# A change to a kernel

A Trainium2 kernel in raw Bass. Each change is traced through the code before it is run; then its result is given, and at the end why.

## The inputs

From the reference program:

~~~python
kernel_name = 'mk_rec_standalone_d1_rec_r8_69d5db'
_drawn_inputs = setup_inputs
def setup_inputs(seed: int=0):
    np.random.seed(seed)
    _w = jnp.asarray
    def _rec_inputs():
        import jax
        import jax.numpy as jnp
        _rk = jax.random.key(seed)
        r_target_item = -9.80646e-05 + 1.00041 * jax.random.normal(jax.random.fold_in(_rk, 1), (2048, 64), jnp.float32)
        r_history_sequence = -9.97791e-05 + 0.999858 * jax.random.normal(jax.random.fold_in(_rk, 2), (2048, 200, 64), jnp.float32)
        r_mask = jax.random.randint(jax.random.fold_in(_rk, 3), (2048, 1, 200), 0, 2, jnp.int32)
        return (r_target_item, r_history_sequence, r_mask)
    r_target_item, r_history_sequence, r_mask = _rec_inputs()
    def _L0_rec_setup():
        import jax, jax.numpy as jnp
        import numpy as np
        INPUT_DIM = 64
        ATTN_DIM = 128
        SCALE = ATTN_DIM ** 0.5
        key = jax.random.key(seed)
        k1, k2, k3, k4, k5, k6, k7 = jax.random.split(key, 7)
        B, L = (1024, 200)
        target_item = jax.random.normal(k1, (B, INPUT_DIM), dtype=jnp.float32)
        history_sequence = jax.random.normal(k2, (B, L, INPUT_DIM), dtype=jnp.float32)
        mask = jax.random.randint(k3, (B, 1, L), 0, 2, dtype=jnp.int32)
        s = 1.0 / np.sqrt(INPUT_DIM)
        W_q = jax.random.normal(k4, (INPUT_DIM, ATTN_DIM), dtype=jnp.float32) * s
        W_k = jax.random.normal(k5, (INPUT_DIM, ATTN_DIM), dtype=jnp.float32) * s
        W_v = jax.random.normal(k6, (INPUT_DIM, ATTN_DIM), dtype=jnp.float32) * s
        W_o = jax.random.normal(k7, (ATTN_DIM, INPUT_DIM), dtype=jnp.float32) * (1.0 / np.sqrt(ATTN_DIM))
        return {'target_item': target_item, 'history_sequence': history_sequence, 'mask': mask, 'W_q': W_q, 'W_k': W_k, 'W_v': W_v, 'W_o': W_o}
    _L0_rec_all = _L0_rec_setup()
    _L0_rec_in = {k: v for k, v in _L0_rec_all.items() if k in ('W_q', 'W_k', 'W_v', 'W_o')}
    del _L0_rec_all
    return {'r_target_item': r_target_item, 'r_history_sequence': r_history_sequence, 'r_mask': r_mask, 'L0_rec_W_q': _L0_rec_in['W_q'], 'L0_rec_W_k': _L0_rec_in['W_k'], 'L0_rec_W_v': _L0_rec_in['W_v'], 'L0_rec_W_o': _L0_rec_in['W_o']}
def setup_inputs(seed=0):
    import zlib
    import numpy as np
    out = dict(_drawn_inputs(seed))
    spreads = {}
    factors = {}
    for name, (base, spread) in spreads.items():
        noise = np.random.default_rng([zlib.crc32(name.encode()), seed]).standard_normal(out[name].shape)
        drawn = base * np.exp(spread * noise) if base else spread * noise
        out[name] = jnp.asarray(drawn.astype(out[name].dtype))
    for name, factor in factors.items():
        out[name] = (out[name] * factor).astype(out[name].dtype)
    return out
~~~

## The kernel

This version passes the check below.

~~~python
from contextlib import ExitStack
import concourse.bass as bass
from concourse import mybir
F32 = mybir.dt.float32
I32 = mybir.dt.int32
ALU = mybir.AluOpType
ACT = mybir.ActivationFunctionType
AX_X = mybir.AxisListType.X
P = 128
B, L, D, A = 2048, 200, 64, 128
SCALE = float(A) ** 0.5
BLOCKS = B // P
DIRECT = BLOCKS // 4
WINDOWS = BLOCKS - DIRECT
TILES, STEPS, PAIRS, PAR = 4, 4, 4, 2
TP = STEPS * PAIRS
L0, L1, LR = 128, 64, 8
COLS = P // TILES
CHUNKS = WINDOWS * STEPS
CHUNK = -(-L * DIRECT // CHUNKS)
BLOCK_CHUNKS = CHUNKS // DIRECT
assert CHUNK * BLOCK_CHUNKS >= L
LOAD_BEHIND = 1
WEIGH_BEHIND = 1
CUTS = ((0, L0), (2 * L0, L1), (2 * (L0 + L1), LR))
C_ID, C_SELS, C_SELC, C_SELD, C_SELE, C_SEL1, C_SELR, C_END = 0, 128, 130, 138, 146, 148, 212, 244
ACT_ORDER = [(f"F{f}", s) for s in range(STEPS) for f in (0, 1, 4, 2, 3)] + [("FR", STEPS - 1)]
ACT_FILLS = [(name, s, k % 2) for k, (name, s) in enumerate(ACT_ORDER)]
DVE_FILLS = [("F5", 0, 0), ("F5", 1, 1), ("F5", 2, 0), ("F5", 3, 0), ("CT", 3, 1), ("OUT", 3, 1)]
EARLY_F5 = 2
ACT_N, DVE_N = len(ACT_FILLS), len(DVE_FILLS)
def attention_kernel(nc, target, target_t, history, direct, mask, direct_mask, weights, consts, out):
    with ExitStack() as ctx:
        def sb(name, shape, dt=F32):
            return ctx.enter_context(nc.sbuf_tensor(name, shape, dt))
        def bank(name):
            return ctx.enter_context(nc.psum_tensor(name, [P, 512], F32))
        def sem(name):
            return ctx.enter_context(nc.semaphore(name))
        hist = sb("hist", [P, STEPS, TILES, 2, 2 * L])
        h0 = sb("h0", [P, STEPS, TILES, PAIRS * P])
        h1 = sb("h1", [P, TILES, STEPS, 2 * P])
        hr = sb("hr", [P, TILES, P])
        rest = sb("rest", [P, TILES, TP, LR])
        g_all = sb("g_all", [P, WINDOWS * P])
        g_cols = sb("g_cols", [P, TILES, STEPS, 2, COLS])
        tgt = sb("tgt", [P, BLOCKS, D])
        tgt_t = sb("tgt_t", [D, B])
        msk = sb("msk", [P, L], I32)
        const = sb("const", [P, C_END])
        w0 = sb("w0", [P, TILES, STEPS, COLS])
        w1 = sb("w1", [P, 2, TILES, COLS])
        wr = sb("wr", [P, TILES, COLS])
        msk_own = sb("msk_own", [P, 2 * L])
        masked = sb("masked", [P, 2 * L])
        att = sb("att", [P, 3 * P])
        picked = sb("picked", [P, 18, D])
        csum = sb("csum", [P, P])
        csum_t = sb("csum_t", [D, P])
        dhist = sb("dhist", [P, STEPS, CHUNK, D])
        dmask = sb("dmask", [P, WINDOWS, STEPS * CHUNK], I32)
        dg = sb("dg", [P, WINDOWS + 1, D])
        dg_now = sb("dg_now", [P, 2, D])
        by_g = sb("by_g", [P, 2, CHUNK, D])
        by_a = sb("by_a", [P, 2, CHUNK, D])
        dscore = sb("dscore", [P, CHUNK])
        dmasked = sb("dmasked", [P, CHUNK])
        datt = sb("datt", [P, 2, CHUNK])
        parts = sb("parts", [P, WINDOWS, STEPS, D])
        dsum = sb("dsum", [P, DIRECT, D])
        dsum_t = sb("dsum_t", [D, DIRECT, P])
        w_s = sb("w_s", [A, 4, D])
        warm = sb("warm", [P, 1])
        m_score = sb("m_score", [D, 2, D])
        m_out = sb("m_out", [D, D])
        ps_score, ps_c0, ps_c1, ps_misc = bank("ps_score"), bank("ps_c0"), bank("ps_c1"), bank("ps_misc")
        ba = [bank("ba0"), bank("ba1")]
        bd = [bank("bd0"), bank("bd1")]
        ps_at = ps_misc[:, 0:3 * P]
        ps_cr = ps_misc[:, 3 * P:4 * P]
        ident = const[:, C_ID:C_ID + P]
        loaded = [[sem(f"hist_loaded{s}{half}") for half in range(2)] for s in range(STEPS)]
        weights_loaded, tgt_t_loaded, const_loaded = sem("weights_loaded"), sem("tgt_t_loaded"), sem("const_loaded")
        tgt_loaded, msk_loaded = sem("tgt_loaded"), sem("msk_loaded")
        out_stored = sem("out_stored")
        zeroed = sem("zeroed")
        prep_pe, prep_done = sem("prep_pe"), sem("prep_done")
        g_placed = sem("g_placed")
        rest_copied = sem("rest_copied")
        scored = sem("scored")
        msk_placed, masked_done, att_ready = sem("msk_placed"), sem("masked_done"), sem("att_ready")
        at_done = sem("at_done")
        weights_placed = sem("weights_placed")
        ctx_done, ctx_read = sem("ctx_done"), sem("ctx_read")
        csum_ready = sem("csum_ready")
        dloaded = [sem(f"direct_loaded{s}") for s in range(STEPS)]
        dmask_loaded, dg_set = sem("dmask_loaded"), sem("dg_set")
        by_g_done, dscored, dmasked_done, datt_done = sem("by_g_done"), sem("dscored"), sem("dmasked_done"), sem("datt_done")
        by_a_done, part_done, dsum_done = sem("by_a_done"), sem("part_done"), sem("dsum_done")
        ctx_late_done = sem("ctx_late_done")
        dsum_turned, dsum_copied, dproduct_done = sem("dsum_turned"), sem("dsum_copied"), sem("dproduct_done")
        direct_done, window_done = sem("direct_done"), sem("window_done")
        act_filled, act_emptied = sem("act_filled"), sem("act_emptied")
        dve_filled, dve_emptied = sem("dve_filled"), sem("dve_emptied")
        def index(fills, name, s):
            return next(i for i, x in enumerate(fills) if x[0] == name and x[1] == s)
        def back(w, s, n):
            if s < n:
                w, s = w - 1, s + STEPS
            return None if isinstance(w, int) and w < 0 else (w, s - n)
        def ge(eng, s, value):
            if not isinstance(value, int) or value > 0:
                eng.wait_ge(s, value)
        block = ctx.enter_context(nc.Block())
        @block.sync
        def _(sp):
            def value(x):
                return x if isinstance(x, int) else sp.snap(x)
            def load(block, s, half):
                sp.dma_start(hist[:, s, 2 * half:2 * half + 2].rearrange("p t q l -> p (t q l)"),
                             history[bass.ds(block, 1), half].rearrange("o p n -> (o p) n")).then_inc(loaded[s][half], 16)
            def load_direct(block, s):
                sp.dma_start(dhist[:, s].rearrange("p l d -> p (l d)"),
                             direct[bass.ds(block, 1)].rearrange("o p n -> (o p) n")).then_inc(dloaded[s], 16)
            def load_mask(row):
                sp.dma_start(msk[:], mask[bass.ds(row, P), :]).then_inc(msk_loaded, 16)
            def load_target(first, end):
                sp.dma_start(tgt[:, first:end].rearrange("p w d -> p (w d)"), target[:, first * D:end * D]).then_inc(tgt_loaded, 16)
            def store(first, end):
                sp.dma_start(out[:, first * D:end * D], tgt[:, first:end].rearrange("p w d -> p (w d)")).then_inc(out_stored, 16)
            def window(w):
                last = w - 1
                for s in range(STEPS):
                    if s == STEPS - 1:
                        row, placed = value(w * P), value(w)
                        sp.wait_ge(msk_placed, placed)
                        load_mask(row)
                    block = value(w * STEPS + s)
                    filled = value(last * ACT_N + index(ACT_FILLS, "F4", s) + 1)
                    sp.wait_ge(act_filled, filled)
                    load(block, s, 0)
                    if s < EARLY_F5:
                        filled = value(last * DVE_N + index(DVE_FILLS, "F5", s) + 1)
                        sp.wait_ge(dve_filled, filled)
                    else:
                        filled = value(last * ACT_N + index(ACT_FILLS, "F3", s) + 1)
                        sp.wait_ge(act_filled, filled)
                    load(block, s, 1)
                    direct_beside(w, s)
            def direct_beside(w, s):
                if back(w, s, LOAD_BEHIND) is None:
                    return
                w, s = back(w, s, LOAD_BEHIND)
                block = value(w * STEPS + s)
                if not isinstance(w, int) or w > 0:
                    taken = value((w - 1) * STEPS + s + 1)
                    sp.wait_ge(by_a_done, taken)
                load_direct(block, s)
            sp.dma_start(w_s[:].rearrange("a k d -> a (k d)"), weights).then_inc(weights_loaded, 16)
            sp.dma_start(tgt_t[:], target_t).then_inc(tgt_t_loaded, 16)
            sp.dma_start(const[:], consts).then_inc(const_loaded, 16)
            for s in range(STEPS):
                load(s, s, 0)
                load(s, s, 1)
                if s == 0:
                    load_mask(0)
                direct_beside(0, s)
            sp.dma_start(dmask[:].rearrange("p w l -> p (w l)"), direct_mask).then_inc(dmask_loaded, 16)
            load_target(0, WINDOWS)
            window(1)
            with sp.Fori(2, WINDOWS) as w:
                window(w)
            for s in range(LOAD_BEHIND):
                direct_beside(WINDOWS, s)
            load_target(WINDOWS, BLOCKS)
            sp.wait_ge(dve_emptied, (WINDOWS - 1) * DVE_N + index(DVE_FILLS, "OUT", STEPS - 1) + 1)
            store(0, WINDOWS - 1)
            sp.wait_ge(direct_done, 1)
            store(WINDOWS, BLOCKS)
            sp.wait_ge(window_done, 1)
            store(WINDOWS - 1, WINDOWS)
            sp.wait_ge(out_stored, 16 * 3)
        @block.gpsimd
        def _(pool):
            nc.gpsimd.memset(g_cols[:], 0.0).then_inc(zeroed, 1)
            nc.gpsimd.memset(w0[:], 0.0).then_inc(zeroed, 1)
            def times_g(w, s):
                n, b = w * STEPS + s, s % 2
                pool.wait_ge(dloaded[s], (w + 1) * 16)
                ge(pool, dscored, n - 1)
                pool.wait_ge(dg_set, w * 2 + b + 1)
                nc.gpsimd.tensor_tensor(by_g[:, b], dhist[:, s], dg_now[:, b].rearrange("p (o d) -> p o d", o=1).broadcast_to([P, CHUNK, D]),
                                        ALU.mult).then_inc(by_g_done, 1)
            def times_a(w, s):
                n, b = w * STEPS + s, s % 2
                pool.wait_ge(datt_done, n + 1)
                ge(pool, part_done, n - 1)
                nc.gpsimd.tensor_tensor(by_a[:, b], dhist[:, s], datt[:, b].rearrange("p (l o) -> p l o", o=1).broadcast_to([P, CHUNK, D]),
                                        ALU.mult).then_inc(by_a_done, 1)
            for s in range(STEPS):
                times_g(0, s)
                if s > 0:
                    times_a(0, s - 1)
            with pool.Fori(1, WINDOWS) as w:
                for s in range(STEPS):
                    times_g(w, s)
                    if s > 0:
                        times_a(w, s - 1)
                    else:
                        times_a(w - 1, STEPS - 1)
            times_a(WINDOWS - 1, STEPS - 1)
        @block.scalar
        def _(act):
            def place_g(w, first, end):
                us = slice(2 * first, 2 * end)
                for par in range(PAR):
                    rows = slice(par * D, (par + 1) * D)
                    if isinstance(w, int):
                        src = g_all[rows, w * P:(w + 1) * P]
                    else:
                        src = g_all[rows, bass.ds(w * P, P)]
                    src = src.rearrange("p (t u i r) -> p t u i r", t=TILES, u=STEPS * 2, i=2)[:, :, us, :, par]
                    flat = g_cols[rows].rearrange("p t s q c -> p t (s q c)")
                    dst = bass.AP(flat.tensor, flat.offset + par + us.start * (COLS + 4),
                                  [flat.ap[0], [STEPS * 2 * COLS, TILES], [COLS + 4, us.stop - us.start], [2, 2]])
                    last = nc.scalar.copy(dst, src)
                last.then_inc(g_placed, 1)
            def place_mask(w):
                act.wait_ge(msk_loaded, (w + 1) * 16)
                ge(act, masked_done, w)
                at = 0
                for cut, n in CUTS:
                    for i in range(2):
                        last = nc.scalar.activation(msk_own[:, cut + i * n:cut + (i + 1) * n], msk[:, at:at + n], ACT.Copy,
                                                    scale=const[:, C_SELS + i:C_SELS + i + 1])
                    at += n
                last.then_inc(msk_placed, 1)
            def copy_rest(w, s):
                for half in range(2):
                    act.wait_ge(loaded[s][half], (w + 1) * 16)
                if s == 0:
                    ge(act, act_filled, w * ACT_N)
                nc.scalar.copy(rest[:, :, s * PAIRS:(s + 1) * PAIRS, :].rearrange("p t (q i) l -> p t q (i l)", i=2),
                               hist[:, s, :, :, 2 * (L0 + L1):2 * L]).then_inc(rest_copied, 1)
            def window(w, more):
                k = 0
                for name, s, b in ACT_FILLS:
                    k += 1
                    act.wait_ge(act_filled, w * ACT_N + k)
                    if name == "F4":
                        dst = h1[:, 0:2, s, :]
                        src = ba[b][:].rearrange("p (t n) -> p t n", t=2)
                    elif name == "FR":
                        dst, src = hr[:].rearrange("p t n -> p (t n)"), ba[b][:]
                    else:
                        dst = h0[:, s, int(name[1]), :]
                        src = ba[b][:]
                    nc.scalar.copy(dst, src).then_inc(act_emptied, 1)
                    if name == "F3" and s < STEPS - 1:
                        copy_rest(w, s + 1)
                    if name == "F3" and s == 1:
                        place_mask(w)
                    if name == "F3" and s == 2 and more:
                        place_g(w + 1, 0, 2)
                    if name == "FR" and more:
                        copy_rest(w + 1, 0)
                        place_g(w + 1, 2, STEPS)
            act.wait_ge(zeroed, 2)
            nc.scalar.copy(warm[:], w0[:, 0, 0, 0:1])
            act.wait_ge(prep_done, 2)
            place_g(0, 0, 2)
            place_g(0, 2, STEPS)
            act.wait_ge(const_loaded, 16)
            act.wait_ge(prep_done, 5)
            copy_rest(0, 0)
            window(0, True)
            with act.Fori(1, WINDOWS - 1) as w:
                window(w, True)
            window(WINDOWS - 1, False)
            act.wait_ge(csum_ready, WINDOWS)
            for at, n, ps, c, done, count in ((8, 8, ps_c1[:], C_SELD, ctx_late_done, 1), (16, 2, ps_cr, C_SELE, ctx_late_done, 2),
                                              (0, 8, ps_c0[:], C_SELC, ctx_done, WINDOWS)):
                act.wait_ge(done, count)
                for k in range(n):
                    op = nc.scalar.activation(picked[:, at + k, :], ps[:, k * D:(k + 1) * D], ACT.Copy, scale=const[:, c + k:c + k + 1])
                op.then_inc(ctx_read, 1)
            act.wait_ge(dsum_turned, 1)
            nc.scalar.copy(dsum_t[:].rearrange("p k n -> p (k n)"), bd[0][0:D, :]).then_inc(dsum_copied, 1)
        @block.vector
        def _(dve):
            dve.wait_ge(zeroed, 2)
            dve.wait_ge(prep_pe, 1)
            nc.vector.tensor_scalar(m_score[:], ba[1][0:D, 0:D].rearrange("p (o d) -> p o d", o=1).broadcast_to([D, 2, D]),
                                    1.0 / SCALE, None, ALU.mult)
            nc.vector.tensor_copy(m_out[:], ba[1][0:D, D:2 * D]).then_inc(prep_done, 1)
            dve.wait_ge(prep_pe, 2)
            nc.vector.tensor_copy(g_all[:, 0:512], ba[0][:]).then_inc(prep_done, 1)
            dve.wait_ge(prep_pe, 3)
            nc.vector.memset(dg[:, WINDOWS], 0.0)
            nc.vector.tensor_copy(dg[:, 0:WINDOWS].rearrange("p (k r) d -> p k r d", k=DIRECT),
                                  ba[1][:, P:P + DIRECT * D].rearrange("p (k o d) -> p k o d", k=DIRECT, o=1)
                                  .broadcast_to([P, DIRECT, WINDOWS // DIRECT, D])).then_inc(prep_done, 1)
            for q in (1, 2):
                dve.wait_ge(prep_pe, 3 + q)
                nc.vector.tensor_copy(g_all[:, q * 512:(q + 1) * 512], bd[q - 1][:]).then_inc(prep_done, 1)
            dve.wait_ge(prep_done, 3)
            for b in range(2):
                nc.vector.tensor_copy(dg_now[:, b], dg[:, 0, :]).then_inc(dg_set, 1)
            def weigh(w, s):
                n, b = w * STEPS + s, s % 2
                dve.wait_ge(by_g_done, n + 1)
                if isinstance(w, int) and n == 0:
                    dve.wait_ge(dmask_loaded, 16)
                if s >= 2 and not (isinstance(w, int) and w == WINDOWS - 1):
                    g = dg[:, w + 1, :] if isinstance(w, int) else dg[:, bass.ds(w + 1, 1), :].rearrange("p o d -> p (o d)")
                    nc.vector.tensor_scalar(dg_now[:, b], g, 1.0, None, ALU.mult).then_inc(dg_set, 1)
                nc.vector.tensor_reduce(dscore[:], by_g[:, b], AX_X, ALU.add).then_inc(dscored, 1)
                dve.wait_ge(dscored, n + 1)
                m = dmask[:, w, s * CHUNK:(s + 1) * CHUNK] if isinstance(w, int) else \
                    dmask[:, bass.ds(w, 1), s * CHUNK:(s + 1) * CHUNK].rearrange("p o l -> p (o l)")
                nc.vector.tensor_tensor(dmasked[:], dscore[:], m, ALU.mult).then_inc(dmasked_done, 1)
                dve.wait_ge(dmasked_done, n + 1)
                ge(dve, by_a_done, n - 1)
                nc.vector.tensor_scalar(datt[:, b], dmasked[:], 0.0, None, ALU.max).then_inc(datt_done, 1)
            def add_up(w, s):
                n, b = w * STEPS + s, s % 2
                dve.wait_ge(by_a_done, n + 1)
                dst = parts[:, w, s, :] if isinstance(w, int) else parts[:, bass.ds(w, 1), s, :].rearrange("p o d -> p (o d)")
                nc.vector.tensor_reduce(dst, by_a[:, b].rearrange("p l d -> p d l"), AX_X, ALU.add).then_inc(part_done, 1)
            def weigh_behind(w, s):
                at = back(w, s, WEIGH_BEHIND)
                if at is not None:
                    weigh(*at)
            def add_up_behind(w, s):
                at = back(w, s, WEIGH_BEHIND + 1)
                if at is not None:
                    add_up(*at)
            def window(w, sums, final=False):
                base, fills = w * DVE_N, DVE_FILLS
                def empty(name, s):
                    i = index(fills, name, s)
                    b = fills[i][2]
                    dve.wait_ge(dve_filled, base + i + 1)
                    if name == "F5":
                        op = nc.vector.tensor_copy(h1[:, 2:4, s, :], bd[b][:].rearrange("p (t n) -> p t n", t=2))
                    elif name == "CT":
                        op = nc.vector.tensor_copy(csum_t[:], bd[b][0:D, 0:P])
                    op.then_inc(dve_emptied, 1)
                for s in range(STEPS - 1):
                    if final and s < 2:
                        for k in range(DIRECT - 1)[s::2]:
                            sum_block(k)
                    weigh_behind(w, s)
                    if s == STEPS - 2 and sums:
                        if final:
                            add_up_behind(w, s)
                        pick(w)
                        empty("F5", s)
                    else:
                        add_up_behind(w, s)
                        if final and s == 1:
                            dve.wait_ge(part_done, CHUNKS - STEPS)
                            nc.vector.tensor_reduce(dsum[:, DIRECT - 1, :], chunk_parts[:, :, (DIRECT - 1) * BLOCK_CHUNKS:CHUNKS - STEPS],
                                                    AX_X, ALU.add).then_inc(dsum_done, 1)
                        empty("F5", s)
                s = STEPS - 1
                dve.wait_ge(scored, w + 1)
                dve.wait_ge(msk_placed, w + 1)
                nc.vector.tensor_tensor(masked[:], ps_score[:, 0:2 * L], msk_own[:], ALU.mult).then_inc(masked_done, 1)
                dve.wait_ge(masked_done, w + 1)
                for k, (cut, n) in enumerate(CUTS):
                    a, b = (masked[:, cut + i * n:cut + (i + 1) * n].rearrange("p (o l) -> p o l", o=1).broadcast_to([P, P // n, n])
                            for i in range(2))
                    op = nc.vector.tensor_tensor(att[:, k * P:(k + 1) * P].rearrange("p (o l) -> p o l", l=n), a, b, ALU.add)
                op.then_inc(att_ready, 1)
                empty("F5", s)
                empty("CT", s)
                if sums and not final:
                    add_up_behind(w, s - 1)
                dve.wait_ge(at_done, w + 1)
                flat = w0[:].rearrange("p t s c -> p t (s c)")
                dst = bass.AP(flat.tensor, flat.offset, [flat.ap[0], [STEPS * COLS, TILES], [COLS + 8, STEPS], [1, 8]])
                nc.vector.tensor_scalar(dst, ps_at[:, 0:P].rearrange("p (t s k) -> p t s k", t=TILES, s=STEPS),
                                        0.0, None, ALU.max)
                for sp_ in range(2):
                    nc.vector.scalar_tensor_tensor(
                        out=w1[:, sp_], in0=ps_at[:, P:2 * P].rearrange("p (t c) -> p t c", t=TILES), scalar=0.0,
                        in1=const[:, C_SEL1 + sp_ * COLS:C_SEL1 + (sp_ + 1) * COLS].rearrange("p (o c) -> p o c", o=1).broadcast_to([P, TILES, COLS]),
                        op0=ALU.max, op1=ALU.mult)
                nc.vector.scalar_tensor_tensor(
                    out=wr[:], in0=ps_at[:, 2 * P:3 * P].rearrange("p (t c) -> p t c", t=TILES), scalar=0.0,
                    in1=const[:, C_SELR:C_SELR + COLS].rearrange("p (o c) -> p o c", o=1).broadcast_to([P, TILES, COLS]),
                    op0=ALU.max, op1=ALU.mult).then_inc(weights_placed, 1)
                weigh_behind(w, s)
                finish(w, base + index(fills, "OUT", s) + 1)
                if final:
                    weigh_behind(w + 1, 0)
                add_up_behind(w, s)
            def pick_part(part):
                at, n, ps, c = ((0, 8, ps_c0[:], C_SELC), (8, 8, ps_c1[:], C_SELD), (16, 2, ps_cr, C_SELE))[part]
                nc.vector.tensor_tensor(picked[:, at:at + n, :], ps.rearrange("p (k d) -> p k d", d=D),
                                        const[:, c:c + n].rearrange("p (k o) -> p k o", o=1).broadcast_to([P, n, D]),
                                        ALU.mult).then_inc(ctx_read, 1)
            chunk_parts = parts[:].rearrange("p w s d -> p d (w s)")
            def sum_block(k):
                dve.wait_ge(part_done, (k + 1) * BLOCK_CHUNKS)
                nc.vector.tensor_reduce(dsum[:, k, :], chunk_parts[:, :, k * BLOCK_CHUNKS:(k + 1) * BLOCK_CHUNKS],
                                        AX_X, ALU.add).then_inc(dsum_done, 1)
            def pick(w):
                dve.wait_ge(ctx_done, w)
                for part in range(3):
                    pick_part(part)
                dve.wait_ge(ctx_read, w * 3)
                nc.vector.tensor_reduce(csum[:, 0:D], picked[:].rearrange("p k d -> p d k"), AX_X, ALU.add).then_inc(csum_ready, 1)
            def finish(w, filled):
                dve.wait_ge(dve_filled, filled)
                if isinstance(w, int) and w == 0:
                    nc.vector.tensor_copy(picked[:, 0, :], bd[1][:, 0:D]).then_inc(dve_emptied, 1)
                    dve.wait_ge(tgt_loaded, 16)
                    return
                last = w - 1
                t = tgt[:, last, :] if isinstance(last, int) else tgt[:, bass.ds(last, 1), :].rearrange("p o d -> p (o d)")
                op = nc.vector.tensor_tensor(t, bd[1][:, 0:D], t, ALU.add)
                op.then_inc(dve_emptied, 1)
            nc.vector.memset(csum[:], 0.0).then_inc(csum_ready, 1)
            window(0, False)
            window(1, True)
            with dve.Fori(2, WINDOWS - 1) as w:
                window(w, True)
            window(WINDOWS - 1, True, final=True)
            add_up_behind(WINDOWS, 0)
            add_up(WINDOWS - 1, STEPS - 1)
            dve.wait_ge(ctx_read, WINDOWS * 3)
            nc.vector.tensor_reduce(csum[:, 0:D], picked[:].rearrange("p k d -> p d k"), AX_X, ALU.add).then_inc(csum_ready, 1)
            dve.wait_ge(tgt_loaded, 16 * 2)
            dve.wait_ge(dproduct_done, 1)
            nc.vector.tensor_tensor(tgt[:, WINDOWS:BLOCKS, :], bd[1][:, 0:DIRECT * D].rearrange("p (k d) -> p k d", d=D),
                                    tgt[:, WINDOWS:BLOCKS, :], ALU.add).then_inc(direct_done, 1)
            n = WINDOWS * DVE_N
            dve.wait_ge(dve_filled, n + 1)
            nc.vector.tensor_copy(csum_t[:], ba[0][0:D, 0:P]).then_inc(dve_emptied, 1)
            dve.wait_ge(dve_filled, n + 2)
            nc.vector.tensor_tensor(tgt[:, WINDOWS - 1, :], ba[1][:, 0:D], tgt[:, WINDOWS - 1, :], ALU.add).then_inc(window_done, 1)
        @block.tensor
        def _(pe):
            pe.wait_ge(weights_loaded, 16)
            nc.tensor.matmul(ba[1][0:D, 0:D], w_s[:, 0, :], w_s[:, 1, :], start=True, stop=True)
            nc.tensor.matmul(ba[1][0:D, D:2 * D], w_s[:, 2, :], w_s[:, 3, :], start=True, stop=True).then_inc(prep_pe, 1)
            pe.wait_ge(prep_done, 1)
            pe.wait_ge(tgt_t_loaded, 16)
            for q, b in enumerate((ba[0], bd[0], bd[1])):
                nc.tensor.matmul(b[:], m_score[:].rearrange("p o d -> p (o d)"),
                                 tgt_t[:, q * 512:(q + 1) * 512], start=True, stop=True).then_inc(prep_pe, 1)
                if q == 0:
                    for k in range(DIRECT):
                        rows = (WINDOWS + k) * P
                        op = nc.tensor.matmul(ba[1][:, P + k * D:P + (k + 1) * D], tgt_t[:, rows:rows + P], m_score[:, 0, :],
                                              start=True, stop=True)
                    op.then_inc(prep_pe, 1)
            def score(w, s, q):
                if q == 0:
                    for half in range(2):
                        pe.wait_ge(loaded[s][half], (w + 1) * 16)
                if s == 0 and q == 0:
                    pe.wait_ge(g_placed, 2 * w + 1)
                    ge(pe, masked_done, w)
                if s == 2 and q == 0:
                    pe.wait_ge(g_placed, 2 * w + 2)
                for t in range(TILES):
                    r = nc.tensor.matmul(ps_score[t * COLS:(t + 1) * COLS, 0:2 * L], g_cols[:, t, s, q, :],
                                         hist[:, s, t, q, :],
                                         start=(s == 0 and q == 0), stop=(s == STEPS - 1 and q == 1),
                                         tile_position=(0, t * COLS))
                if s == STEPS - 1 and q == 1:
                    r.then_inc(scored, 1)
            def sum0(w, s):
                pe.wait_ge(act_emptied, (w - 1) * ACT_N + index(ACT_FILLS, "F3", s) + 1)
                for t in range(TILES):
                    r = nc.tensor.matmul(ps_c0[t * COLS:(t + 1) * COLS, :], w0[:, t, s, :], h0[:, s, t, :],
                                     start=(s == 0), stop=(s == STEPS - 1), tile_position=(0, t * COLS))
                return r
            def sum1(w, j):
                pe.wait_ge(act_emptied, (w - 1) * ACT_N + index(ACT_FILLS, "F4", 2 * j + 1) + 1)
                pe.wait_ge(dve_emptied, (w - 1) * DVE_N + index(DVE_FILLS, "F5", 2 * j + 1) + 1)
                for t in range(TILES):
                    r = nc.tensor.matmul(ps_c1[t * COLS:(t + 1) * COLS, :], w1[:, j, t, :],
                                     h1[:, t, 2 * j:2 * j + 2, :].rearrange("p s n -> p (s n)"),
                                     start=(j == 0), stop=(j == 1), tile_position=(0, t * COLS))
                return r
            def sum_rest(w):
                pe.wait_ge(act_emptied, w * ACT_N)
                for t in range(TILES):
                    r = nc.tensor.matmul(ps_cr[t * COLS:(t + 1) * COLS, :], wr[:, t, :], hr[:, t, :],
                                         start=True, stop=True, tile_position=(0, t * COLS))
                return r
            def before_sums(w):
                pe.wait_ge(weights_placed, w)
                ge(pe, ctx_read, (w - 1) * 3)
            def free(w, fills, n, emptied, banks, name, s):
                i = index(fills, name, s)
                b = fills[i][2]
                last = max(k for k in range(-n, i) if fills[k % n][2] == b)
                ge(pe, emptied, w * n + last + 1)
                return banks[b]
            def act_bank(w, name, s):
                return free(w, ACT_FILLS, ACT_N, act_emptied, ba, name, s)
            def dve_bank(w, name, s):
                return free(w, DVE_FILLS, DVE_N, dve_emptied, bd, name, s)
            def turn0(w, s, t):
                ps = act_bank(w, f"F{t}", s)
                for r in range(PAIRS):
                    op = nc.tensor.transpose(ps[:, r * P:(r + 1) * P], hist[:, s, t, r // 2, r % 2 * L0:(r % 2 + 1) * L0], ident)
                op.then_inc(act_filled, 1)
            def turn1(w, s, half):
                if not half:
                    pe.wait_ge(rest_copied, w * STEPS + s + 1)
                ps = dve_bank(w, "F5", s) if half else act_bank(w, "F4", s)
                for k in range(4):
                    t, c = 2 * half + k // 2, k % 2
                    op = nc.tensor.transpose(ps[:, k * P:(k + 1) * P], hist[:, s, t, c, 2 * L0:2 * (L0 + L1)], ident)
                op.then_inc(dve_filled if half else act_filled, 1)
            def turn_rest(w):
                pe.wait_ge(rest_copied, (w + 1) * STEPS)
                ps = act_bank(w, "FR", STEPS - 1)
                for t in range(TILES):
                    op = nc.tensor.transpose(ps[:, t * P:(t + 1) * P], rest[:, t, :, :].rearrange("p r l -> p (r l)"), ident)
                op.then_inc(act_filled, 1)
            def turn_weights(w):
                pe.wait_ge(att_ready, w + 1)
                ge(pe, ctx_read, w * 3)
                for k in range(len(CUTS)):
                    op = nc.tensor.transpose(ps_at[:, k * P:(k + 1) * P], att[:, k * P:(k + 1) * P], ident)
                op.then_inc(at_done, 1)
            def csum_turn(w, b):
                pe.wait_ge(csum_ready, w + 1)
                nc.tensor.transpose(b[:, 0:P], csum[:], ident).then_inc(dve_filled, 1)
            def out_product(b, emptied):
                pe.wait_ge(dve_emptied, emptied)
                nc.tensor.matmul(b[:, 0:D], csum_t[:], m_out[:], start=True, stop=True).then_inc(dve_filled, 1)
            def window(w, sums, more):
                for s in range(STEPS):
                    last = s == STEPS - 1
                    ahead = (lambda q: score(w, s + 1, q)) if not last else (lambda q: score(w + 1, 0, q))
                    if sums:
                        if s == 0:
                            before_sums(w)
                            sum0(w, 0)
                        elif s == 1:
                            sum0(w, 1)
                            sum0(w, 2)
                        elif s == 2:
                            sum1(w, 1)
                            sum_rest(w).then_inc(ctx_done, 1)
                    turn0(w, s, 0)
                    turn0(w, s, 1)
                    if sums:
                        if s == 0:
                            sum1(w, 0)
                        elif s == 1:
                            sum0(w, 3)
                    if s >= EARLY_F5:
                        turn1(w, s, 1)
                    if last:
                        csum_turn(w, dve_bank(w, "CT", s))
                    turn1(w, s, 0)
                    turn0(w, s, 2)
                    if last:
                        turn_weights(w)
                    if more or not last:
                        ahead(0)
                    turn0(w, s, 3)
                    if s < EARLY_F5:
                        turn1(w, s, 1)
                    if last:
                        out_product(dve_bank(w, "OUT", s), w * DVE_N + index(DVE_FILLS, "CT", s) + 1)
                        turn_rest(w)
                    if more or not last:
                        ahead(1)
            score(0, 0, 0)
            score(0, 0, 1)
            pe.wait_ge(prep_done, 5)
            pe.wait_ge(const_loaded, 16)
            window(0, False, True)
            with pe.Fori(1, WINDOWS - 1) as w:
                window(w, True, True)
            window(WINDOWS - 1, True, False)
            w = WINDOWS
            before_sums(w)
            sum1(w, 0)
            sum1(w, 1).then_inc(ctx_late_done, 1)
            sum_rest(w).then_inc(ctx_late_done, 1)
            for s in range(STEPS):
                op = sum0(w, s)
            op.then_inc(ctx_done, 1)
            pe.wait_ge(dsum_done, DIRECT)
            pe.wait_ge(dve_emptied, w * DVE_N)
            for k in range(DIRECT - 1):
                nc.tensor.transpose(bd[0][0:D, k * P:(k + 1) * P], dsum[:, k, :], ident)
            last_block = bd[0][0:D, (DIRECT - 1) * P:DIRECT * P]
            nc.tensor.matmul(last_block, dsum[:, DIRECT - 1, :], ident, start=True, stop=False)
            for s in range(STEPS):
                pe.wait_ge(part_done, CHUNKS - STEPS + s + 1)
                op = nc.tensor.matmul(last_block, parts[:, WINDOWS - 1, s, :], ident, start=False, stop=(s == STEPS - 1))
            op.then_inc(dsum_turned, 1)
            pe.wait_ge(dsum_copied, 1)
            for k in range(DIRECT):
                op = nc.tensor.matmul(bd[1][:, k * D:(k + 1) * D], dsum_t[:, k, :], m_out[:], start=True, stop=True)
            op.then_inc(dproduct_done, 1)
            csum_turn(w, ba[0])
            out_product(ba[1], w * DVE_N + 1)
def constants():
    import numpy as np
    c = np.zeros((P, C_END), np.float32)
    p = np.arange(P)
    c[:, C_ID:C_ID + P] = np.eye(P)
    b = p % COLS
    s, pr, par = b // 8, b // 2 % PAIRS, b % 2
    c[p, C_SELS + pr % 2] = 1
    c[p, C_SELC + pr * 2 + par] = 1
    c[p, C_SELD + (s % 2) * 4 + (pr // 2) * 2 + par] = 1
    c[p, C_SELE + par] = 1
    col = np.arange(COLS)
    for j in range(2):
        c[:, C_SEL1 + j * COLS:C_SEL1 + (j + 1) * COLS] = (col // 16 == j) & (col // 2 % 2 == (p // L1)[:, None])
    c[:, C_SELR:C_SELR + COLS] = col // 2 == (p // LR)[:, None]
    return c
def kernel(**inputs):
    import numpy as np
    import concourse.bacc as bacc
    from concourse.bass_utils import run_bass_kernel_spmd
    nc = bacc.Bacc("TRN2", target_bir_lowering=False, num_devices=1)
    history = np.asarray(inputs["r_history_sequence"])
    hist = history[:WINDOWS * P].reshape(WINDOWS, TILES, STEPS, 2, 2, PAR, L, D)
    hist = hist.transpose(0, 2, 5, 7, 1, 3, 4, 6)
    laid, at = [], 0
    for _, n in CUTS:
        laid.append(hist[..., at:at + n].reshape(WINDOWS * STEPS, P, TILES, 2, 2 * n))
        at += n
    hist = np.concatenate(laid, axis=-1).reshape(WINDOWS * STEPS, P, 2, TILES * 2 * L)
    hist = np.ascontiguousarray(hist.transpose(0, 2, 1, 3))
    direct = np.zeros((DIRECT, P, BLOCK_CHUNKS * CHUNK, D), history.dtype)
    direct[:, :, :L] = history[WINDOWS * P:].reshape(DIRECT, P, L, D)
    direct = direct.reshape(DIRECT, P, BLOCK_CHUNKS, CHUNK * D).transpose(0, 2, 1, 3)
    mask = np.asarray(inputs["r_mask"]).reshape(B, L)
    direct_mask = np.zeros((DIRECT, P, BLOCK_CHUNKS * CHUNK), mask.dtype)
    direct_mask[:, :, :L] = mask[WINDOWS * P:].reshape(DIRECT, P, L)
    direct_mask = direct_mask.transpose(1, 0, 2).reshape(P, WINDOWS, STEPS * CHUNK)
    target = np.asarray(inputs["r_target_item"]).reshape(B, D)
    wq, wk, wv, wo = (np.asarray(inputs[f"L0_rec_W_{x}"]) for x in "qkvo")
    weights = np.stack([wq.T, wk.T, wv.T, wo], axis=1)
    arrays = {
        "target": np.ascontiguousarray(target.reshape(BLOCKS, P, D).transpose(1, 0, 2)).reshape(P, BLOCKS * D),
        "target_t": np.ascontiguousarray(target.T),
        "history": hist,
        "direct": np.ascontiguousarray(direct).reshape(CHUNKS, P, CHUNK * D),
        "mask": np.ascontiguousarray(mask),
        "direct_mask": np.ascontiguousarray(direct_mask).reshape(P, CHUNKS * CHUNK),
        "weights": np.ascontiguousarray(weights).reshape(A, 4 * D),
        "consts": constants(),
    }
    args = [nc.dram_tensor(n, a.shape, mybir.dt.from_np(a.dtype), kind="ExternalInput").ap() for n, a in arrays.items()]
    out = nc.dram_tensor("out", (P, BLOCKS * D), F32, kind="ExternalOutput").ap()
    attention_kernel(nc, *args, out)
    r = run_bass_kernel_spmd(nc, [arrays], core_ids=[0])
    return np.ascontiguousarray(r.results[0]["out"].reshape(P, BLOCKS, D).transpose(1, 0, 2)).reshape(B, D)
~~~

## The check

Each version is built for the chip and then run in the instruction-level simulator with its race detector on. The run must end, and the outputs must be finite and agree with the reference within bounds. A version can fail by a data race, a semaphore race, a deadlock, NaN or inf, wrong values, a read of memory that it has not written, or a refusal by the build. The simulator fills memory that was never written with NaN and refuses most reads of bytes that still belong to an earlier tile.

## Change 1, to the kernel above

~~~diff
--- before.py
+++ after.py
@@ -162,10 +162,10 @@
             for s in range(STEPS):
                 load(s, s, 0)
                 load(s, s, 1)
-                if s == 0:
+                direct_beside(0, s)
+                if s == LOAD_BEHIND:
                     load_mask(0)
-                direct_beside(0, s)
-            sp.dma_start(dmask[:].rearrange("p w l -> p (w l)"), direct_mask).then_inc(dmask_loaded, 16)
+                sp.dma_start(dmask[:].rearrange("p w l -> p (w l)"), direct_mask).then_inc(dmask_loaded, 16)
             load_target(0, WINDOWS)
             window(1)
             with sp.Fori(2, WINDOWS) as w:
~~~

### Trace

1. The diff has one hunk, in the sync engine's prologue loop `for s in range(STEPS)`.
   - `direct_beside(0, s)` now precedes the mask load. It touches `dhist` and `dloaded[s]`.
   - `load_mask(0)` moves from `s == 0` to `s == LOAD_BEHIND`, which is 1. It touches `msk` and `msk_loaded`.
   - The `dmask` DMA goes from 12 to 16 spaces of indentation, which puts it in the loop body and outside the `if`. It touches `dmask` and `dmask_loaded`.

2. Issue order by hand:
   - s=0: hist 0/0, hist 0/1, nothing from `direct_beside` (`back(0, 0, 1)` gives w=-1, so None), dmask #1.
   - s=1: hist 1/0, hist 1/1, direct block 0 into `dhist[:, 0]`, mask rows 0..127, dmask #2.
   - s=2: two hist loads, direct block 1, dmask #3.
   - s=3: two hist loads, direct block 2, dmask #4.
   - Then come `load_target(0, WINDOWS)` and `window(1)`.

3. Does the later mask load starve or hang anything? `place_mask(0)` waits `msk_loaded >= 16`, and the load is issued in the prologue with no wait in front of it: `direct_beside(0, s)` with integer w=0 skips the `by_a_done` wait. The next `load_mask` sits in `window(1)` behind `sp.wait_ge(msk_placed, placed)` with placed=1, so the first mask load has landed and been read by then. The value 32 for w=1 comes from that load alone. This move is harmless.

4. Are the direct loads changed? Steps 1 to 3 load blocks 0 to 2 with one increment each. Block 3 is loaded at `direct_beside(1, 0)`, where back gives (0, 3), also without a `by_a_done` wait. `times_g(0, s)` waits `dloaded[s] >= 16`, one DMA per semaphore. These counts are the same as before.

5. Which accesses touch `dmask`? Its writers are now DMAs #1 to #4, all with destination `dmask[:]`, shape [128, 12*4*CHUNK]. CHUNKS = 12*4 = 48 and CHUNK = ceil(200*4/48) = 17, so each row is 816 int32, or 3264 bytes. Its readers are the `m` slices in `weigh`. The only wait is `dve.wait_ge(dmask_loaded, 16)` at n == 0.

6. Does anything order dmask #1 before dmask #2? Between them SP issues only DMAs; there is no `wait_ge` on `dmask_loaded` or on anything else. Sharing one issuing queue does not help: the Trainium skill's DMA page says that completion is not FIFO per issuing engine, that a later descriptor may finish its write before an earlier one, and that only the completion semaphore orders two DMAs. So four writes of the same bytes are unordered. The bytes carried are identical, but the accesses still conflict.

7. Is the reader protected? In `weigh(0, 0)` the Vector engine waits `by_g_done >= 1`, then `dmask_loaded >= 16`, then reads `dmask[:, 0, 0:17]`. The semaphore's final value is 64. A wait for 16 covers at most one DMA's worth of increments, so #2, #3 and #4 may still be writing while the multiply reads. Middle trips such as `weigh(5, 2)` wait on `dmask_loaded` no more. Nothing in the listing ever waits for 64, and the read in `weigh(0, 0)` also races with #2, #3 and #4.

8. Is the semaphore itself ambiguous? Up to four DMAs in flight add 16 each to `dmask_loaded`, each in parts of 1 from its engines. The value 16 can therefore be made from a mixture of #1 and #2. That is a possible second fault of the same duplication, at the Vector wait.

9. Which comes first? The Vector wait follows `by_g_done`, which needs direct block 0 to land (128 partitions * 17*64*4 = 4352 bytes each) and a GpSimd multiply over 1088 elements per partition. Dmask #2 is issued just two DMAs after direct block 0, with no wait. The write against write conflict is thus reached before the Vector engine tests the semaphore.

10. Could values or progress fail instead? All four DMAs carry the same `direct_mask`, so finite results would stay right, and every wait threshold is still reached. No space grows.

11. Weighing: the unordered overlapping writes of `dmask`, with the unordered read behind them, exist on every schedule and are met first. The mixed semaphore count ranks second. The forecast is a data race on `dmask`.

Verdict before the run: it fails with a data race (chance of passing: 4 in 100).

### Result

The version failed with a data race.

~~~text
RaceCondition: Single-core race (core 0)
WRITE(dmask) without proper synchronization with prior op WRITE(dmask) that updates dmask_loaded to 16, but this WRITE only waited on dmask_loaded >= 0. Both are SDMA packets (numbered per (queue, engine) ring, over the whole run, in the order their producers registered them): prior is packets on HWDGE queue of SP (qSPDynamicHW) engines 0,1,2,3,4,5,6,7,8,9,10,11,12,13,14,15 (#5 on engine 0); current is packets on HWDGE queue of SP (qSPDynamicHW) engines 0,1,2,3,4,5,6,7,8,9,10,11,12,13,14,15 (#10 on engine 0): same ring (engine 0), but no packet from #5 up to (not including) #10 carries DMB or  [cut]
Prior Instruction I-57 :  SP DMACopy out=[dt.int32@dmask_set:[[816, 128], [1, 816]]] in=[dt.int32@direct_mask_set:[[816, 128], [1, 816]]] queue=qSPDynamicHW mode=Copy oob_is_err=True cce_op=AluOpType.bypass single_packet=False ant_dge_precooked=True  update:S[dmask_loaded]+=16
Current Instruction I-62 :  SP DMACopy out=[dt.int32@dmask_set:[[816, 128], [1, 816]]] in=[dt.int32@direct_mask_set:[[816, 128], [1, 816]]] queue=qSPDynamicHW mode=Copy oob_is_err=True cce_op=AluOpType.bypass single_packet=False ant_dge_precooked=True  update:S[dmask_loaded]+=16
~~~

## Trying a fix

Step 6 found it: I-57 and I-62 are dmask #1 and #2, ring packets #5 and #10, and the second waited only on `dmask_loaded >= 0`. The repair must issue that DMA once; inside the `s == LOAD_BEHIND` branch it also keeps the earlier load.

~~~diff
--- before.py
+++ after.py
@@ -166,5 +166,5 @@
                 if s == LOAD_BEHIND:
                     load_mask(0)
-                sp.dma_start(dmask[:].rearrange("p w l -> p (w l)"), direct_mask).then_inc(dmask_loaded, 16)
+                    sp.dma_start(dmask[:].rearrange("p w l -> p (w l)"), direct_mask).then_inc(dmask_loaded, 16)
             load_target(0, WINDOWS)
             window(1)
~~~

`LOAD_BEHIND` is 1, so the branch runs once: `dmask` gets one write and `dmask_loaded` ends at 16, exactly what `weigh(0, 0)` awaits before its first read. Later reads follow on the same engine. The remaining risk is a second fault in the moved `load_mask(0)`, but it has no earlier conflicting access, and the next mask load waits for `msk_placed >= 1`. No buffer or semaphore is added, so a pass is very likely. Chance of passing: 96 in 100.

The patched version passed the check.

The run confirms that with one write to `dmask` the race is gone and no second fault shows; the patched version was not run on a chip. The patch cures the fault. It gives up only the repeated loads and keeps both the later mask load and a `dmask` load ahead of the last history loads. Putting the DMA back after the loop would also issue it once, but would take back its earlier place. Issuing it once is not the only repair, although the try says that the repair must do so: four issues with a completion wait between each two, and a Vector wait for 64, would also be ordered.

## Why change 1 failed

The deciding rule is on the Trainium skill's DMA page: one ring does not by itself order two writes, and the ordering a kernel author has is the completion semaphore. Before the change no such wait was needed between writes, because the `dmask` DMA stood after the loop and was issued once, and `dve.wait_ge(dmask_loaded, 16)` covered its whole increment.

On a chip, harm looks unlikely (not run). All four copies carry the same bytes. `by_g_done` also needs the full count of direct block 0. That block is issued after I-57 over all 16 engines, and its strongly ordered increments land only after each engine's earlier writes. The first copy has thus landed before the Vector engine reads.

The trace in hindsight. Step 6 decided it, on the named pair. The result settles that the checker objects to two writes of identical bytes. Step 8's mixed count was not reported. It is possible in the counter, but `dve.wait_ge(by_g_done, n + 1)` comes first and likely implies that the first copy has landed, so the mixture would not expose unwritten bytes. The read race of step 7 was not reported either. The patched version has neither: one DMA supplies the whole 16 that `dve.wait_ge(dmask_loaded, 16)` awaits. The pass also bears out step 3, since the mask load stays at `s == LOAD_BEHIND`.

To carry over. When a DMA is moved near or into a Python loop, count from its indentation how often it is issued, and compare the total increment with the one wait on its semaphore. Two DMAs issued from SP that write the same addresses need a completion wait between them even when they carry the same data.
